# A change to a kernel

A Trainium2 kernel in raw Bass. Each change is traced through the code before it is run; then its result is given, and at the end why.

## The inputs

The reference program's inputs, by name, type and shape:

~~~text
x: float32 [4, 512, 128]
ctx_1024: float32 [4, 154, 128]
g_xattn: float32 [2]
g_ffn: float32 [2]
L0_xattn_Wq: float32 [128, 128]
L0_xattn_bq: float32 [128]
L0_xattn_Wk: float32 [128, 128]
L0_xattn_bk: float32 [128]
L0_xattn_Wv: float32 [128, 128]
L0_xattn_bv: float32 [128]
L0_xattn_Wo: float32 [128, 128]
L0_xattn_bo: float32 [128]
L0_ffn_w_gate: float32 [384, 128]
L0_ffn_w_up: float32 [384, 128]
L0_ffn_w_down: float32 [128, 384]
L1_xattn_Wq: float32 [128, 128]
L1_xattn_bq: float32 [128]
L1_xattn_Wk: float32 [128, 128]
L1_xattn_bk: float32 [128]
L1_xattn_Wv: float32 [128, 128]
L1_xattn_bv: float32 [128]
L1_xattn_Wo: float32 [128, 128]
L1_xattn_bo: float32 [128]
L1_ffn_wf: float32 [128, 128]
L1_ffn_uf: float32 [128, 128]
L1_ffn_bf: float32 [128]
L1_ffn_wi: float32 [128, 128]
L1_ffn_ui: float32 [128, 128]
L1_ffn_bi: float32 [128]
L1_ffn_wc: float32 [128, 128]
L1_ffn_uc: float32 [128, 128]
L1_ffn_bc: float32 [128]
L1_ffn_wo: float32 [128, 128]
L1_ffn_uo: float32 [128, 128]
L1_ffn_bo: float32 [128]
L1_ffn_in_c: float32 [128]
~~~

## The kernel

This version passes the check below. Parts that the changes do not touch are left out, as marked.

~~~python
from contextlib import ExitStack
import numpy as np
import concourse.bass as bass
from concourse import mybir
F32 = mybir.dt.float32
F32R = mybir.dt.float32r
I16 = mybir.dt.int16
U16 = mybir.dt.uint16
ALU = mybir.AluOpType
ACT = mybir.ActivationFunctionType
AX = mybir.AxisListType
P = 128
B, T, C = 4, 512, 128
TT = T // P
S = 154
H, D = 16, 8
G, J = 4, 4
NF = 3
TAIL0 = S - 32
OWN = P - TAIL0
SCALE = float(D) ** -0.5
EPS = 1e-5
NEG = -2.0 ** 126
QMAX = 32767.0
WMAX = 7.0
SMIN = 1e-12
NBLK = 36
PARTS = 4
SLOTS = 20
TILES = H + G
ROUNDS = 6
EARLY, LAST = 3, 13
PRING = 8
SRING = 2
MRING = 3
FRING = 7
WQ, WV, WO = 0, 1, 2
WL1 = 3
WF, UF, WI, UI, WC, UC, WOUT, UOUT = range(6, 14)
NW = 14
BQ, BF, BI, BC, INC, BK = 0, 2, 3, 4, 5, 6
NCOL = BK + 2 * G
RV, RO, RFO, RG = 0, 2, 4, 5
def max_units(layer):
    units = []
    for qt in range(TT):
        heads, keys = (J, P) if layer == 1 and qt == 0 else (J // 2, S)
        units += [(qt, h, heads, keys) for h in range(0, H, heads)]
    return units
UNITS = [max_units(0), max_units(1)]
def late(layer, b):
    return b == 0 or (layer == 1 and b == B - 1)
def units_at(layer, i, slot):
    n = len(UNITS[layer])
    share = lambda k: range(n * k // (EARLY + LAST), n * (k + 1) // (EARLY + LAST))
    taken = []
    if slot < LAST and 0 <= i + 1 < B:
        first = 0 if slot == 0 and late(layer, i + 1) else slot + EARLY
        taken += [(i + 1, u) for k in range(first, slot + EARLY + 1) for u in share(k)]
    if slot >= SLOTS - EARLY and i + 2 < B and not late(layer, i + 2):
        taken += [(i + 2, u) for u in share(slot - SLOTS + EARLY)]
    return taken
def units_before(n):
    return sum(len(UNITS[m // B]) for m in range(n))
PE_PLAN = [(1, "tail0", -1), (2, "tail1", -1), (4, "pre", 2), (6, "q", 2), (6, "round0", 0), (8, "wo", -1),
           (9, "round1", 0), (13, "round2", 0), (14, "top", 1), (15, "post", -1), (16, "state0", -1), (17, "step0", -1),
           (17, "round3", 0), (17, "state1", -1), (18, "step1", -1), (18, "state2", -1), (19, "step2", -1)]
ACT_PLAN = [(5, "pre", 2), (7, "q", 2), (14, "top", 1), (16, "post", -1), (17, "step0", -1), (18, "step1", -1),
            (19, "step2", -1)]
DVE_PLAN = [(0, "stat pre", 2), (3, "pre", 2), (3, "div0", -1), (4, "div1", -1), (5, "div2", -1), (6, "div3", -1),
            (7, "q", 2), (9, "wo", -1), (10, "stat post", -1), (13, "top", 1), (14, "post", -1), (16, "amax", -1),
            (19, "step", -1)]
MISC_USERS = ("wo", "pre", "q", "post", "top")
WEIGHTS_AT = (0, B, 3)
def planned(plan, layer, i, slot):
    for at, what, shift in plan:
        if at == slot and 0 <= i + shift < B and (i >= 0 or shift < 2) and (layer == 1 or not what.startswith(("step", "state"))) and (layer == 0 or what != "amax"):
            yield what, i + shift
def norm_order():
    order = []
    for layer in range(2):
        for i in range(-2, B + 1):
            order += [(kind, layer, b) for kind, b in (("pre", i + 2), ("post", i - 1)) if 0 <= b < B]
    return order
NORMS = norm_order()
norm_no = {name: k for k, name in enumerate(NORMS)}
def misc_plan():
    order = []
    for layer in range(2):
        order += [(what, layer, b) for b in range(2) for what in ("pre", "q")]
        for i in range(-1, B + 1):
            for slot in range(SLOTS):
                order += [(what, layer, b) for what, b in planned(PE_PLAN, layer, i, slot) if what in MISC_USERS]
                if (layer, i, slot) == WEIGHTS_AT:
                    order += [("w", 0), ("w", 1), ("w", 2)]
        if layer == 0:
            for k in range(5):
                order += [("gt", k), ("gb", k)]
    return order
def program(nc, x, w, wkr, ctxT, tailT, wffn, cols, rows, consts, out):
    with ExitStack() as ctx:
        def sb(name, shape, dt=F32):
            return ctx.enter_context(nc.sbuf_tensor("sb_" + name, shape, dt))
        def bank(name):
            return ctx.enter_context(nc.psum_tensor("ps_" + name, [P, 512], F32))
        def sem(name):
            return ctx.enter_context(nc.semaphore(name))
# ... lines 108 to 110 left out
        tail_sb = sb("tail", [P, B, P])
        wf_sb = sb("wf", [P, NBLK, 32])
        wabs = sb("wabs", [P, 3, NBLK])
        wkr_sb = sb("wkr", [P, 2, G, P])
        wfT = sb("wfT", [P, 9, C])
        cols_sb = sb("cols", [P, NCOL])
        lcols = sb("lcols", [P, 2 * G])
        hcols = sb("hcols", [P, NCOL])
        rows_sb = sb("rows", [P, 6, C])
        tg = sb("tg", [P, 4])
        bog = sb("bog", [P, 2, C])
        bvt = sb("bvt", [P, 2, C])
        consts_sb = sb("consts", [P, 3 * P + 35])
        ident = consts_sb[:, 0:P]
        cmask = consts_sb[:, P:3 * P + 32]
        own = consts_sb[:, 3 * P + 32:3 * P + 33]
        lowrow = consts_sb[:, 3 * P + 33:3 * P + 34]
        keyrow = consts_sb[:, 3 * P + 34:3 * P + 35]
        identr = sb("identr", [P, P], F32R)
        maskr = sb("maskr", [P, 2 * P + 32], F32R)
        maskM, maskT, maskE = maskr[:, 0:P], maskr[:, P:2 * P], maskr[:, 2 * P:2 * P + 32]
        ones = sb("ones", [P, P])
        stat6 = sb("stat6", [P, 4, TT, 6])
        mv = sb("mv", [P, 4, TT, 2])
# ... lines 135 to 140 left out
        KT = sb("KT", [P, B, G, P], F32R)
        V4 = sb("V4", [P, B, G, J, 32])
        VT = sb("VT", [P, B, G, 64])
        kf = sb("kf", [P, 2, 308])
        kh = sb("kh", [P, 2, 308], F32R)
# ... lines 146 to 150 left out
        amax = sb("amax", [P, 5, 12])
# ... lines 152 to 155 left out
        with ExitStack() as stretch:
            def sb_here(name, shape, dt=F32):
                return stretch.enter_context(nc.sbuf_tensor("sb_" + name, shape, dt))
# ... lines 159 to 172 left out
        with ExitStack() as stretch:
            def sb_here(name, shape, dt=F32):
                return stretch.enter_context(nc.sbuf_tensor("sb_" + name, shape, dt))
# ... lines 176 to 183 left out
        top = [bank(f"top{n}") for n in range(MRING)]
        pv = [bank(f"pv{n}") for n in range(2)]
        misc = bank("misc")
        fbank = score + top + pv
        ybank = score + pv
        kbank = score + top
        x_in = [sem(f"x_in{b}") for b in range(B)]
        w_in, small_in, k_in, tail_in, wl_in, wf_in = (
            sem(n) for n in ("w_in", "small_in", "k_in", "tail_in", "wl_in", "wf_in"))
        const_r = sem("const_r")
        gates = sem("gates")
        hcol_r, lcol_r = sem("hcol_r"), sem("lcol_r")
        bias_r = sem("bias_r")
        ones_r, half_r = sem("ones_r"), sem("half_r")
        q4_clear, kd_clear = sem("q4_clear"), sem("kd_clear")
# ... lines 199 to 201 left out
        kf_r, kh_r, k4_r = sem("kf_r"), sem("kh_r"), sem("k4_r")
# ... lines 203 to 243 left out
        def fill_misc(pe, name):
            if use[name] > 0:
                pe.wait_ge(*misc_read(misc_uses[use[name] - 1]))
        def weight(n):
            return wsb[:, n, :]
        @block.sync
        def _(sp):
            xd = x.rearrange("b (t p) c -> p b t c", p=P)
            sp.dma_start(xr[:, 0:TT, :], xd[:, 0]).then_inc(x_in[0], 16)
            sp.dma_start(wsb[:, 0:WL1, :], w[:, 0:WL1, :]).then_inc(w_in, 16)
            sp.dma_start(ctx_sb[:, :, :], ctxT).then_inc(k_in, 16)
            sp.dma_start(wkr_sb[:, :, :, :], wkr).then_inc(k_in, 16)
            sp.dma_start(tail_sb[:, :, :], tailT).then_inc(tail_in, 16)
            for b in range(1, B):
                sp.dma_start(xr[:, TT * b:TT * b + TT, :], xd[:, b]).then_inc(x_in[b], 16)
            sp.dma_start(wf_sb[:, :, :], wffn).then_inc(wf_in, 16)
            sp.dma_start(wsb[:, WL1:NW, :], w[:, WL1:NW, :]).then_inc(wl_in, 16)
            def queries(layer, b):
                n = B * layer + b
                sp.wait_ge(q4_clear, 3 * layer + min(b, 2) + 1)
                if n >= 3:
                    sp.wait_ge(score_r, TILES * (n - 2))
                for a, (src, ready) in enumerate(((qh, qh_r), (ql, ql_r), (qh, qh_r))):
                    sp.wait_ge(ready, n + 1)
                    sp.dma_start(Q4[n % 3][a:P:PARTS, :, :].bitcast(F32),
                                 src[:, n % 2, :].bitcast(F32)).then_inc(q_in[n % 3], 16)
            def tops(layer, b):
                n = B * layer + b
                sp.wait_ge(nmT_r, n + 1)
                for a in range(2):
                    sp.dma_start(Q4[n % 3][3 + PARTS * a:P:32, :, :].bitcast(F32),
                                 nmT[16 * a:16 * a + 16, n % 2, :].bitcast(F32)).then_inc(m_in[n % 3], 16)
            for layer in range(2):
                queries(layer, 0)
                queries(layer, 1)
                for i in range(-1, B + 1):
                    if 0 <= i and i + 2 < B:
                        queries(layer, i + 2)
                    if 0 <= i + 1 < B:
                        tops(layer, i + 1)
            od = out.rearrange("b (t p) c -> p b t c", p=P)
            for b in range(B):
                sp.wait_ge(out_r, b + 1)
                sp.dma_start(od[:, b], xr[:, TT * b:TT * b + TT, :]).then_inc(out_in, 16)
            sp.wait_ge(out_in, 16 * B)
        @block.gpsimd
        def _(pool):
            chained = [0]
            chain = ctx.enter_context(nc.semaphore("pool_chain"))
            def link(ins):
                chained[0] += 1
                ins.then_inc(chain, 1)
                pool.wait_ge(chain, chained[0])
            pool.memset(half[:, :], -0.5).then_inc(half_r, 1)
            def clear(layer):
                if layer == 1:
                    pool.wait_ge(o_r, B)
                    for b in range(3):
                        pool.memset(Q4[(B + b) % 3][:, :, :].bitcast(F32), 0.0).then_inc(q4_clear, 1)
                    pool.wait_ge(n3_r, B)
                for n in range(2):
                    pool.memset(Kd[n][:, :, :, :].bitcast(F32), 0.0).then_inc(kd_clear, 1)
            def keys_late():
                for g in range(G):
                    for part in range(2):
                        k = 2 * (G + g) + part
                        pool.wait_ge(kf_r, k + 1)
                        pool.wait_ge(kh_r, k + 1)
                        if k == 2 * G:
                            pool.wait_ge(score_r, TILES * B)
                        dst = K4[:, g, 2 * part:2 * part + 2, :].rearrange("p b s -> p (b s)")
                        pool.tensor_tensor(dst, kf[:, k % 2, :], kh[:, k % 2, :].bitcast(F32), ALU.subtract)\
                            .then_inc(k4_r, 1)
            def diagonal(layer, b):
                n = B * layer + b
                pool.wait_ge(top_r, units_before(n - 1))
                for j in range(J):
                    q = slice(32 * j, 32 * j + 32)
                    ins = pool.tensor_scalar(Kd[n % 2][q, :, j, :], K4[q, :, b, :].bitcast(F32), keyrow[q, 0:1], 1.0,
                                             ALU.mult, ALU.mult)
                    if j < J - 1:
                        link(ins)
                ins.then_inc(kd_r, 1)
                pool.wait_ge(kd_r, n + 1)
            def tail_keys(layer):
                pool.wait_ge(k4_r, 8 * layer + 8)
                for j in range(J):
                    q = slice(32 * j, 32 * j + 32)
                    ins = pool.tensor_copy(KT[q, :, :, 32 * j:32 * j + 32],
                                           K4[q, :, :, TAIL0:S].rearrange("p g b s -> p b g s"))
                    if j < J - 1:
                        link(ins)
                ins.then_inc(kt_r, 1)
                pool.wait_ge(kt_r, layer + 1)
# ... lines 338 to 353 left out
            def values(layer):
                V, E = V4, VT
                if layer == 1:
                    pool.wait_ge(pv_r, ROUNDS * B)
                pool.wait_ge(bias_r, 4)
                for t, bias, dst in ((0, rows_sb[:, RV + layer, :], V), (1, bvt[:, layer, :], E)):
                    pool.wait_ge(vf_r, 2 * layer + t + 1)
                    src = vf[:, t, :].rearrange("p (b g j d) -> p b g j d", b=B, g=G, j=J)
                    bias = bias.rearrange("p (g j d) -> p g j d", g=G, j=J)
                    for j in range(J):
                        for b in range(B):
                            if t == 0:
                                ins = pool.tensor_tensor(V[:, b, :, j, 16 * (j % 2):16 * (j % 2) + D], src[:, b, :, j, :],
                                                         bias[:, :, j, :], ALU.add)
                            else:
                                q = slice(32 * j, 32 * j + 32)
                                ins = pool.tensor_tensor(E[q, b, :, 16 * j:16 * j + D], src[q, b, :, j, :],
                                                         bias[q, :, j, :], ALU.add)
                                if (b, j) != (B - 1, J - 1):
                                    link(ins)
                    if t == 0:
                        link(ins)
                ins.then_inc(v_r, 1)
                pool.wait_ge(v_r, layer + 1)
# ... lines 378 to 389 left out
            def root(k):
                pool.wait_ge(mv_r, k + 1)
                pool.tensor_scalar(var[:, k % 4, :], mv[:, k % 4, :, 1], EPS, 1.0, ALU.add, ALU.mult).then_inc(var_r, 1)
                pool.wait_ge(var_r, k + 1)
                pool.tensor_tensor(rstd[:, k % 4, :], var[:, k % 4, :], half[:, :], ALU.pow).then_inc(rstd_r, 1)
# ... lines 395 to 419 left out
        def _(act):
            act.dma_start(consts_sb[:, :], consts).then_inc(small_in, 16)
            act.dma_start(cols_sb[:, :], cols).then_inc(small_in, 16)
            act.dma_start(rows_sb[:, :, :], rows.partition_broadcast(P)).then_inc(small_in, 16)
            act.wait_ge(small_in, 48)
            act.activation(tg[:, :], rows_sb[:, RG, 0:4], ACT.Tanh).then_inc(gates, 1)
            act.activation(hcols[:, :], cols_sb[:, :], ACT.Copy, scale=0.5).then_inc(hcol_r, 1)
            def copy_k(layer):
                for g in range(G):
                    for part in range(2):
                        k = 2 * (G * layer + g) + part
                        act.wait_ge(kmm, k + 1)
                        if k >= 2:
                            act.wait_ge(k4_r, k - 1)
                        col = G * layer + g
                        act.activation(kf[:, k % 2, :], kbank[k % len(kbank)][:, 0:308], ACT.Identity,
                                       bias=cols_sb[:, BK + col:BK + col + 1]).then_inc(kf_r, 1)
                        act.activation(kh[:, k % 2, :], kbank[k % len(kbank)][:, 0:308], ACT.Identity, bias=lcols[:, col:col + 1],
                                       scale=lowrow).then_inc(kh_r, 1)
            def copy_v(layer):
                for t in range(2):
                    act.wait_ge(vmm, 2 * layer + t + 1)
                    act.activation(vf[:, t, :], pv[t][:, :], ACT.Copy).then_inc(vf_r, 1)
            def diagonal(layer, b):
                n = B * layer + b
                act.wait_ge(k4_r, 8 * layer + 8)
                act.wait_ge(kd_clear, 2 * layer + n % 2 + 1)
                for j in range(J):
                    q = slice(32 * j, 32 * j + 32)
                    ins = act.activation(Kd[n % 2][q, :, j, :], K4[q, :, b, :].bitcast(F32), ACT.Copy, scale=keyrow[q, 0:1])
                ins.then_inc(kd_r, 1)
            def copy_normed(kind, layer, b):
                act.wait_ge(misc_full, use[kind, layer, b] + 1)
                if kind == "pre":
                    if (layer, b) != (0, 0):
                        act.wait_ge(qh_r, B * layer + b)
                    dst = xnT[:, :]
                else:
                    dst = pnT[:, b, :]
                    if layer == 1:
                        act.wait_ge(n16_r, B)
                act.activation(dst, misc[:, :], ACT.Copy).then_inc(xnT_r, 1)
            def copy_q(layer, b):
                n = B * layer + b
                act.wait_ge(misc_full, use["q", layer, b] + 1)
                if n >= 2:
                    act.wait_ge(q_in[(n - 2) % 3], 3 * 16 * ((n - 2) // 3 + 1))
                act.activation(qh[:, n % 2, :], misc[:, :], ACT.Identity,
                               bias=cols_sb[:, BQ + layer:BQ + layer + 1]).then_inc(qh_r, 1)
            def copy_top(layer, b):
                n = B * layer + b
                act.wait_ge(misc_full, use["top", layer, b] + 1)
                if n >= 2:
                    act.wait_ge(m_in[(n - 2) % 3], 2 * 16 * ((n - 2) // 3 + 1))
                act.activation(nmT[:, n % 2, :], misc[0:32, :], ACT.Copy).then_inc(nmT_r, 1)
            def exps(layer, b, t):
                k = TILES * (B * layer + b) + t
                act.wait_ge(score_r, k + 1)
                if k >= PRING:
                    m, old = divmod(k - PRING, TILES)
                    act.wait_ge(pv_r, ROUNDS * m + (old // 4 + 1 if old < H else ROUNDS))
                q0 = P if layer == 1 and t >= H else 0
                act.activation(pr[:, k % PRING, q0:T], score[k % SRING][:, q0:T], ACT.Exp, scale=SCALE).then_inc(exp_r, 1)
            def gate_of(b, k):
                act.wait_ge(gmm, 3 * b + k + 1)
                if b > 0:
                    act.wait_ge(c_r, b + 2)
                bias = (hcols[:, BF:BF + 1], hcols[:, BI:BI + 1], cols_sb[:, BC:BC + 1])[k]
                act.activation(gt[:, k, :], top[k][:, :], ACT.Tanh, bias=bias, scale=(0.5, 0.5, 1.0)[k]).then_inc(gt_r, 1)
            copy_normed("pre", 0, 0)
            copy_q(0, 0)
            act.wait_ge(lcol_r, 1)
            copy_k(0)
            for layer in range(2):
                if layer == 1:
                    diagonal(1, 0)
                    diagonal(1, 1)
                for b in range(1 - layer, 2):
                    copy_normed("pre", layer, b)
                    copy_q(layer, b)
                if layer == 0:
                    diagonal(0, 0)
                    copy_v(0)
                    diagonal(0, 1)
                    act.activation(identr[:, :], ident[:, :], ACT.Copy).then_inc(const_r, 1)
                    act.activation(maskr[:, :], cmask[:, :], ACT.Copy).then_inc(const_r, 1)
                for i in range(-1, B + 1):
                    for slot in range(SLOTS):
                        if 0 <= i < B and slot < TILES:
                            exps(layer, i, slot)
                        for what, b in planned(ACT_PLAN, layer, i, slot):
                            if what in ("pre", "post"):
# ... lines 512 to 523 left out
                if layer == 0:
                    for t in range(24):
                        act.wait_ge(fmm, t + 1)
                        dst = gf if t < 12 else uf
                        act.activation(dst[:, t % 12 // 3, t % 3, :], fbank[t % FRING][:, :], ACT.Copy).then_inc(fev, 1)
                        if t >= 20:
                            c = t - 20
# ... lines 531 to 548 left out
            for b in range(B):
                act.wait_ge(ymm, b + 1)
                act.activation(yt[:, b, :, :], ybank[b][:, :], ACT.Tanh).then_inc(y_r, 1)
        @block.tensor
        def _(pe):
            def keys(layer):
                for g in range(G):
                    for part in range(2):
                        k = 2 * (G * layer + g) + part
                        if k >= len(kbank):
                            pe.wait_ge(kh_r, k - len(kbank) + 1)
                        pe.matmul(kbank[k % len(kbank)][:, 0:308], wkr_sb[:, layer, g, :],
                                  ctx_sb[:, 2 * part:2 * part + 2, :], start=True, stop=True).then_inc(kmm, 1)
            def values(layer):
                pe.wait_ge(tail_in, 16)
                pe.wait_ge(w_in if layer == 0 else wl_in, 16)
                for t in range(2):
                    for b in range(B):
                        keys = (ctx_sb[:, b, 0:P], tail_sb[:, b, :])[t]
                        ins = pe.matmul(pv[t][:, P * b:P * b + P], keys, weight(WL1 * layer + WV), start=True, stop=True)
                    ins.then_inc(vmm, 1)
            def turn_normed(kind, layer, b):
                k = norm_no[kind, layer, b]
                pe.wait_ge(xn_r, k + 1)
                fill_misc(pe, (kind, layer, b))
                for t in range(TT):
                    ins = pe.transpose(misc[:, P * t:P * t + P], xn[:, kind == "post", t, :], ident[:, :])
                ins.then_inc(misc_full, 1)
            def project_q(layer, b):
                pe.wait_ge(xnT_r, norm_no["pre", layer, b] + 1)
                fill_misc(pe, ("q", layer, b))
                pe.matmul(misc[:, :], weight(WL1 * layer + WQ), xnT[:, :], start=True, stop=True).then_inc(misc_full, 1)
# ... lines 581 to 603 left out
            def turn_top(layer, b):
                n = B * layer + b
                pe.wait_ge(nms_r, n + 1)
                fill_misc(pe, ("top", layer, b))
                for t in range(TT):
                    ins = pe.transpose(misc[0:32, P * t:P * t + P],
                                       nms[:, t, :, :, :].rearrange("p a j g -> p (a j g)").bitcast(F32), ident[:, :])
                ins.then_inc(misc_full, 1)
# ... lines 612 to 653 left out
            def project_out(layer, b):
                n = B * layer + b
                pe.wait_ge(oT_r, n + 1)
                fill_misc(pe, ("wo", layer, b))
                for t in range(TT):
                    ins = pe.matmul(misc[:, P * t:P * t + P], oT[:, P * t:P * t + P], weight(WL1 * layer + WO),
                                    start=True, stop=True)
                ins.then_inc(misc_full, 1)
            def state(b, k):
                if k == 0:
                    pe.wait_ge(c_r, b + 2)
                    pe.wait_ge(top_red, units_before(min(B + b + 3, 2 * B)))
                if b > 0:
                    pe.wait_ge(gt_r, 3 * b - 2 + k)
                pe.matmul(top[k][:, :], weight((UF, UI, UC)[k]), cst[:, :], start=True, stop=False, skip_group_check=True)
            def step(b, k):
                if k == 0:
                    pe.wait_ge(xnT_r, norm_no["post", 1, b] + 1)
                pe.matmul(top[k][:, :], weight((WF, WI, WC)[k]), pnT[:, b, :], start=False, stop=True,
                          skip_group_check=True).then_inc(gmm, 1)
            def outputs_x(b):
                if b == 0:
                    pe.wait_ge(exp_r, 2 * TILES * B)
                if b == 2:
                    pe.wait_ge(pvx, 2 * 2 * B)
                pe.matmul(ybank[b][:, :], ones[0:1, :], rows_sb[0:1, RFO:RFO + 1, :].to_broadcast([1, TT, C]),
                          start=True, stop=False, skip_group_check=True)
                for t in range(TT):
                    pe.matmul(ybank[b][:, P * t:P * t + P], pnT[:, b, P * t:P * t + P], weight(WOUT),
                              start=False, stop=False, skip_group_check=True)
            def turn_weights():
                pe.wait_ge(wq_r, 1)
                for k in range(3):
                    fill_misc(pe, ("w", k))
                    for m in range(4 * k, min(4 * k + 4, 9)):
                        blk = wf_sb[:, 4 * m:4 * m + 4, :].rearrange("p a c -> p (a c)")
                        ins = pe.transpose(misc[:, P * (m % 4):P * (m % 4) + P], blk, ident[:, :])
                    ins.then_inc(misc_full, 1)
            def global_top(k):
                pe.wait_ge(amx_r, k + 1)
                fill_misc(pe, ("gt", k))
                pe.transpose(misc[0:1, 0:P], amx[:, k:k + 1], ident[:, :]).then_inc(misc_full, 1)
                pe.wait_ge(gtop_r, k + 1)
                fill_misc(pe, ("gb", k))
                pe.matmul(misc[:, 0:1], ones[0:1, :], gtop[0:1, k:k + 1], start=True, stop=True).then_inc(misc_full, 1)
            pe.wait_ge(small_in, 48)
            turn_normed("pre", 0, 0)
            pe.wait_ge(w_in, 16)
            project_q(0, 0)
            pe.wait_ge(k_in, 32)
            keys(0)
            for b in range(1, 2):
                turn_normed("pre", 0, b)
                project_q(0, b)
            values(0)
            for layer in range(2):
                for i in range(-1, B + 1):
                    for slot in range(SLOTS):
                        if 0 <= i < B and slot < TILES:
                            scores(layer, i, slot)
# ... lines 714 to 736 left out
                if layer == 0:
# ... lines 738 to 759 left out
                    for c in range(B):
                        pe.wait_ge(xod_r if c % 2 else xo_r, c // 2 + 1)
                        if c == 0:
                            pe.wait_ge(kh_r, 4 * G)
                        for t in range(TT):
                            for m in range(NF):
# ... lines 766 to 784 left out
        def _(dve):
            chained = [0]
            chain = ctx.enter_context(nc.semaphore("chain"))
            def link(ins):
                chained[0] += 1
                ins.then_inc(chain, 1)
                dve.wait_ge(chain, chained[0])
            def keys():
                for g in range(G):
                    for part in range(2):
                        k = 2 * g + part
                        dve.wait_ge(kf_r, k + 1)
                        dve.wait_ge(kh_r, k + 1)
                        dst = K4[:, g, 2 * part:2 * part + 2, :].rearrange("p b s -> p (b s)")
                        dve.tensor_tensor(dst, kf[:, k % 2, :], kh[:, k % 2, :].bitcast(F32), ALU.subtract)\
                           .then_inc(k4_r, 1)
            def weights():
                dve.wait_ge(wf_in, 16)
                link(dve.tensor_reduce(wabs[:, 0, :], wf_sb[:, :, :], AX.X, ALU.max, apply_absolute_value=True))
                link(dve.tensor_scalar(wabs[:, 1, :], wabs[:, 0, :], 1.0 / WMAX, SMIN, ALU.mult, ALU.max))
                link(dve.reciprocal(wabs[:, 2, :], wabs[:, 1, :]))
                wide = [P, NBLK, 32]
                link(dve.tensor_tensor(wn16[:, :, :], wf_sb[:, :, :],
                                       wabs[:, 2, :].unsqueeze(2).to_broadcast(wide), ALU.mult))
                link(dve.tensor_scalar(wn16[:, :, :], wn16[:, :, :], WMAX, -WMAX - 1.0, ALU.min, ALU.max))
                dve.tensor_tensor(wf_sb[:, :, :], wn16[:, :, :],
                                  wabs[:, 1, :].unsqueeze(2).to_broadcast(wide), ALU.mult).then_inc(wq_r, 1)
            def norm_stats(kind, layer, b):
                k = norm_no[kind, layer, b]
                if (kind, layer) == ("pre", 0):
                    dve.wait_ge(x_in[b], 16)
                elif kind == "pre":
                    dve.wait_ge(x2_r, b + 1)
                else:
                    dve.wait_ge(res_r, B * layer + b + 1)
                for t in range(TT):
                    ins = dve.bn_stats(stat6[:, k % 4, t, :], xr[:, TT * b + t, :])
                link(ins)
                for t in range(TT):
                    ins = dve.bn_aggr(mv[:, k % 4, t, :], stat6[:, k % 4, t, :])
                ins.then_inc(mv_r, 1)
            def norm(kind, layer, b):
                k = norm_no[kind, layer, b]
                dve.wait_ge(mv_r, k + 1)
                dve.wait_ge(rstd_r, k + 1)
                if B * layer + b > 0:
                    dve.wait_ge(xnT_r, norm_no[kind, (B * layer + b - 1) // B, (b - 1) % B] + 1)
                for t in range(TT):
                    ins = dve.tensor_scalar(xn[:, kind == "post", t, :], xr[:, TT * b + t, :], mv[:, k % 4, t, 0:1],
                                            rstd[:, k % 4, t:t + 1], ALU.subtract, ALU.mult)
                ins.then_inc(xn_r, 1)
            def normed_max(b):
                dve.wait_ge(xn_r, norm_no["post", 0, b] + 1)
                dve.tensor_reduce(amax[:, 0, b:b + 1], xn[:, 1, :, :], AX.XY, ALU.max,
                                  apply_absolute_value=True).then_inc(am_r, 1)
            def q_low(layer, b):
                n = B * layer + b
                dve.wait_ge(qh_r, n + 1)
                if n >= 2:
                    dve.wait_ge(q_in[(n - 2) % 3], 3 * 16 * ((n - 2) // 3 + 1))
                dve.scalar_tensor_tensor(out=ql[:, n % 2, :], in0=misc[:, :],
                                         scalar=cols_sb[:, BQ + layer:BQ + layer + 1],
                                         in1=qh[:, n % 2, :].bitcast(F32), op0=ALU.add,
                                         op1=ALU.subtract).then_inc(ql_r, 1)
            def take_top(layer, b, u):
                k = units_before(B * layer + b) + u
                qt, h0, heads, keys = UNITS[layer][u]
                dve.wait_ge(top_r, k + 1)
                dve.tensor_reduce(nm[:, qt, h0:h0 + heads],
                                  top[k % MRING][:, 0:keys * heads].rearrange("p (h k) -> p h k", h=heads),
                                  AX.X, ALU.max, negate=True).then_inc(top_red, 1)
            def split_top(layer, b):
                n = B * layer + b
                dve.wait_ge(top_red, units_before(n + 1))
                src = nm[:, :, :].rearrange("p t (g j) -> p t j g", g=G)
                part = [nms[:, :, a, :, :] for a in range(2)]
                if n > 0:
                    dve.wait_ge(nmT_r, n)
                dve.tensor_copy(part[0], src).then_inc(nmh_r, 1)
                dve.wait_ge(nmh_r, n + 1)
                dve.tensor_tensor(part[1], src, part[0].bitcast(F32), ALU.subtract).then_inc(nms_r, 1)
            def divide(layer, b, part):
                n = B * layer + b
                if part < 2:
                    dve.wait_ge(pv_r, ROUNDS * n + 5 + part)
                    dve.transpose(oq[:, part, :, :, :].rearrange("p k e r -> p (k e r)"), pv[part][:, :]).then_inc(pvx, 1)
                elif part == 2:
                    dve.wait_ge(pvx, 2 * n + 2)
                    link(dve.reciprocal(orc[:, :, :, :].rearrange("p a k e -> p (a k) e"),
                                        oq[:, :, :, :, D].rearrange("p a k e -> p (a k) e")))
                    for a in range(2):
                        ins = dve.tensor_tensor(oc[:, :, a, :, :], oq[:, a, :, :, 0:D],
                                                orc[:, a, :, :].unsqueeze(3).to_broadcast([P, T // 32, 2, D]), ALU.mult)
                    ins.then_inc(oc_r, 1)
                else:
                    dve.wait_ge(oc_r, n + 1)
                    if n > 0:
                        dve.wait_ge(misc_full, use["wo", (n - 1) // B, (n - 1) % B] + 1)
                    dve.transpose(oT[:, :], oc[:, :, :, :, :].rearrange("p k a e d -> p (k a e d)")).then_inc(oT_r, 1)
            def residual(layer, b):
                n = B * layer + b
                dve.wait_ge(misc_full, use["wo", layer, b] + 1)
                dve.wait_ge(xg_r, n + 1)
                dve.scalar_tensor_tensor(out=xr[:, TT * b:TT * b + TT, :].rearrange("p t c -> p (t c)"),
                                         in0=misc[:, :], scalar=tg[:, layer:layer + 1],
                                         in1=xg[:, n % 2, :, :].rearrange("p t c -> p (t c)"),
                                         op0=ALU.mult, op1=ALU.add).then_inc(res_r, 1)
# ... lines 892 to 903 left out
            def part_max(k, n_parts):
                dve.wait_ge(am_r, am_count[k])
                dve.tensor_reduce(amx[:, k:k + 1], amax[:, k, 0:n_parts], AX.X, ALU.max).then_inc(amx_r, 1)
            def full_max(k):
                dve.wait_ge(misc_full, use["gt", k] + 1)
                dve.tensor_reduce(gtop[0:1, k:k + 1], misc[0:1, 0:P], AX.X, ALU.max).then_inc(gtop_r, 1)
            def factors(src, to, constant, aps):
                while True:
                    first, second = constant, aps[0] if aps else None
                    constant, aps = (aps[1] if len(aps) > 1 else None), aps[2:]
                    ins = dve.tensor_scalar(to, src, first, second, ALU.mult, *((ALU.mult,) if second is not None else ()))
                    if constant is None:
                        return ins
                    link(ins)
                    src = to
            def scale_of(k, raw=1.0, aps=()):
                dve.wait_ge(gtop_r, k + 1)
                dve.wait_ge(misc_full, use["gb", k] + 1)
                factors(misc[:, 0:1], sc[:, k, 0:1], raw, aps).then_inc(smax_r, 1)
                dve.wait_ge(smax_r, k + 1)
                link(dve.tensor_scalar(sc[:, k, 1:2], sc[:, k, 0:1], 1.0 / QMAX, SMIN, ALU.mult, ALU.max))
                link(dve.reciprocal(sc[:, k, 2:3], sc[:, k, 1:2]))
                src, constant = (sc[:, k, 1:2], 0.5) if k == 1 else (sc[:, k, 2:3], raw)
                factors(src, sc[:, k, 3:4], constant, aps).then_inc(sc_r, 1)
                dve.wait_ge(sc_r, k + 1)
            def ffn():
                flat = lambda t, c: t[:, c, :, :].rearrange("p m t -> p (m t)")
                def whole_max(k, c, src):
                    dve.tensor_reduce(amax[:, k, c:c + 1], flat(src, c), AX.X, ALU.max,
                                      apply_absolute_value=True).then_inc(am_r, 1)
                def absmax(k, t, src):
                    dve.wait_ge(fev, t + 1)
                    dve.tensor_reduce(amax[:, k, t % 12:t % 12 + 1], src[:, t % 12 // 3, t % 3, :], AX.X, ALU.max,
                                      apply_absolute_value=True).then_inc(am_r, 1)
# ... lines 938 to 990 left out
                        dve.tensor_scalar(flat(gf, c), flat(g16, c), sc[:, 4, 1:2], None, ALU.mult).then_inc(xod_r, 1)
                for c in range(B):
                    dve.wait_ge(dmm, c + 1)
                    xc = xr[:, TT * c:TT * c + TT, :].rearrange("p t c -> p (t c)")
                    dve.scalar_tensor_tensor(out=xc, in0=fbank[c][:, :], scalar=tg[:, 2:3], in1=xc,
                                             op0=ALU.mult, op1=ALU.add).then_inc(x2_r, 1)
                    if c < 2:
                        norm_stats("pre", 1, c)
                        norm("pre", 1, c)
                    if c == 2:
                        q_low(1, 0)
                q_low(1, 1)
            am_count = {0: 4, 1: 16, 2: 28, 3: 32, 4: 36}
# ... lines 1004 to 1007 left out
            norm("pre", 0, 0)
            dve.wait_ge(small_in, 48)
            dve.tensor_scalar(lcols[:, :], cols_sb[:, BK:BK + 2 * G], lowrow, None, ALU.mult).then_inc(lcol_r, 1)
            dve.wait_ge(gates, 1)
            for n in range(2):
                dve.tensor_scalar(bog[:, n, :], rows_sb[:, RO + n, :], tg[:, n:n + 1], None, ALU.mult).then_inc(bias_r, 1)
            for n in range(2):
                dve.tensor_scalar(bvt[:, n, :], rows_sb[:, RV + n, :], own[:, 0:1], None, ALU.mult).then_inc(bias_r, 1)
            norm_stats("pre", 0, 1)
            q_low(0, 0)
            keys()
            norm("pre", 0, 1)
            q_low(0, 1)
            for layer in range(2):
                for i in range(-1, B + 1):
                    for slot in range(SLOTS):
                        for b, u in units_at(layer, i, slot):
                            take_top(layer, b, u)
                        for what, b in planned(DVE_PLAN, layer, i, slot):
                            if what.startswith("stat"):
                                norm_stats(what[5:], layer, b)
                            elif what.startswith("div"):
                                divide(layer, b, int(what[3]))
                            elif what == "wo":
                                residual(layer, b)
                            elif what in ("pre", "post"):
                                norm(what, layer, b)
# ... lines 1035 to 1042 left out
                        if layer == 0 and i == B - 1 and slot == 16:
                            weights()
                    if layer == 0 and i == B - 1:
                        dve.tensor_scalar(cst[:, :].rearrange("p (t c) -> p t c", c=P),
                                          ones[:, :].unsqueeze(1).to_broadcast([P, TT, P]),
                                          cols_sb[:, INC:INC + 1], 2.0, ALU.mult, ALU.mult).then_inc(c_r, 1)
                        dve.wait_ge(wl_in, 16)
                        for wu in (UF, UI, UC, UOUT):
                            ins = dve.tensor_scalar(wsb[:, wu, :], wsb[:, wu, :], 0.5, None, ALU.mult)
                        ins.then_inc(c_r, 1)
                if layer == 0:
                    ffn()
            for b in range(B):
# ... lines 1056 to 1058 left out
                dve.scalar_tensor_tensor(out=xb, in0=yb, scalar=tg[:, 3:4], in1=xb,
                                         op0=ALU.mult, op1=ALU.add).then_inc(out_r, 1)
_WEIGHTS = ["L0_xattn_Wq", "L0_xattn_Wv", "L0_xattn_Wo", "L1_xattn_Wq", "L1_xattn_Wv", "L1_xattn_Wo",
            "L1_ffn_wf", "L1_ffn_uf", "L1_ffn_wi", "L1_ffn_ui", "L1_ffn_wc", "L1_ffn_uc", "L1_ffn_wo",
            "L1_ffn_uo"]
def constants():
    a = np.arange(P)
    ident = np.eye(P)
    top = np.where(a[None, :] > a[:, None], NEG, 0.0)
    main = np.where(a[:, None] > a[None, :], NEG, 0.0)
    tail = np.where((a % 32)[:, None] > np.arange(32)[None, :] + OWN, NEG, 0.0)
    own = (a % 32 >= OWN)[:, None]
    low = (a % PARTS == 2)[:, None]
    key = (a % PARTS < 3)[:, None]
    return np.concatenate([ident, top, main, tail, own, low, key], axis=1).astype(np.float32)
def kernel(**inputs):
    import concourse.bacc as bacc
    from concourse.bass_utils import run_bass_kernel_spmd
    order = np.arange(C).reshape(G, J, D).transpose(1, 2, 0).reshape(-1)
    turned = []
    for name in _WEIGHTS:
        t = np.asarray(inputs[name]).T
        turned.append(t[:, order] if name.endswith("Wq") else t)
    wkr = np.zeros((C, 2, G, J, 32), np.float32)
    bkr = np.ones((J, 32, 2, G), np.float32)
    for n in range(2):
        wk = np.asarray(inputs[f"L{n}_xattn_Wk"]).T.reshape(C, G, J, D)
        bk = np.asarray(inputs[f"L{n}_xattn_bk"]).reshape(G, J, D)
        for part in range(3):
            wkr[:, n, :, :, part::PARTS] = wk
            bkr[:, part::PARTS, n, :] = bk.transpose(1, 2, 0)
    ctx = np.asarray(inputs["ctx_1024"]).transpose(2, 0, 1)
    tail = np.zeros((C, B, 4, 32), np.float32)
    tail[:, :, :, OWN:] = ctx[:, :, None, P:]
    wffn = [np.asarray(inputs[f"L0_ffn_w_{n}"]).reshape(NF, P, C).transpose(1, 0, 2).reshape(P, -1) for n in ("gate", "up")]
    wffn.append(np.asarray(inputs["L0_ffn_w_down"]))
    cols = [np.asarray(inputs[f"{n}"])[order] for n in ("L0_xattn_bq", "L1_xattn_bq")]
    cols += [np.asarray(inputs[f"L1_ffn_{n}"]) for n in ("bf", "bi", "bc", "in_c")]
    gates = np.zeros(C, np.float32)
    gates[0:2], gates[2:4] = inputs["g_xattn"], inputs["g_ffn"]
    rows = [np.asarray(inputs[n]) for n in ("L0_xattn_bv", "L1_xattn_bv", "L0_xattn_bo", "L1_xattn_bo", "L1_ffn_bo")]
    arrays = {
        "x": np.asarray(inputs["x"]),
        "w": np.stack(turned, axis=1),
        "wkr": wkr.reshape(C, 2, G, P),
        "ctxT": ctx,
        "tailT": tail.reshape(C, B, P),
        "wffn": np.concatenate(wffn, axis=1).reshape(P, NBLK, 32),
        "cols": np.concatenate([np.stack(cols, axis=1), bkr.reshape(P, 2 * G)], axis=1),
        "rows": np.stack(rows + [gates], axis=0),
        "consts": constants(),
    }
    arrays = {k: np.ascontiguousarray(v) for k, v in arrays.items()}
    nc = bacc.Bacc("TRN2", target_bir_lowering=False, num_devices=1)
    args = [nc.dram_tensor(k, v.shape, F32, kind="ExternalInput").ap() for k, v in arrays.items()]
    out = nc.dram_tensor("out", (B, T, C), F32, kind="ExternalOutput").ap()
    program(nc, *args, out)
    result = run_bass_kernel_spmd(nc, [arrays], core_ids=[0])
    return result.results[0]["out"]
~~~

## The check

Each version is built for the chip and then run in the instruction-level simulator with its race detector on. The run must end, and the outputs must be finite and agree with the reference within bounds. A version can fail by a data race, a semaphore race, a deadlock, NaN or inf, wrong values, a read of memory that it has not written, or a refusal by the build. The simulator fills memory that was never written with NaN and refuses most reads of bytes that still belong to an earlier tile.

## Change 1, to the kernel above

~~~diff
--- before.py
+++ after.py
@@ -72,9 +72,11 @@
             (19, "step", -1)]
 MISC_USERS = ("wo", "pre", "q", "post", "top")
 WEIGHTS_AT = (0, B, 3)
+def ahead(layer):
+    return 1 + layer
 def planned(plan, layer, i, slot):
     for at, what, shift in plan:
-        if at == slot and 0 <= i + shift < B and (i >= 0 or shift < 2) and (layer == 1 or not what.startswith(("step", "state"))) and (layer == 0 or what != "amax"):
+        if at == slot and i + shift in range(ahead(layer) if shift == 2 else 0, B) and (layer == 1 or not what.startswith(("step", "state"))) and (layer == 0 or what != "amax"):
             yield what, i + shift
 def norm_order():
     order = []
@@ -87,7 +89,7 @@
 def misc_plan():
     order = []
     for layer in range(2):
-        order += [(what, layer, b) for b in range(2) for what in ("pre", "q")]
+        order += [(what, layer, b) for b in range(ahead(layer)) for what in ("pre", "q")]
         for i in range(-1, B + 1):
             for slot in range(SLOTS):
                 order += [(what, layer, b) for what, b in planned(PE_PLAN, layer, i, slot) if what in MISC_USERS]
@@ -97,7 +99,7 @@
             for k in range(5):
                 order += [("gt", k), ("gb", k)]
     return order
-def program(nc, x, w, wkr, ctxT, tailT, wffn, cols, rows, consts, out):
+def program(nc, x, w, wkr, ctxT, tailT, wffn, cols, rows, consts, masks, out):
     with ExitStack() as ctx:
         def sb(name, shape, dt=F32):
             return ctx.enter_context(nc.sbuf_tensor("sb_" + name, shape, dt))
@@ -120,12 +122,12 @@
         tg = sb("tg", [P, 4])
         bog = sb("bog", [P, 2, C])
         bvt = sb("bvt", [P, 2, C])
-        consts_sb = sb("consts", [P, 3 * P + 35])
+        consts_sb = sb("consts", [P, P + 3])
         ident = consts_sb[:, 0:P]
-        cmask = consts_sb[:, P:3 * P + 32]
-        own = consts_sb[:, 3 * P + 32:3 * P + 33]
-        lowrow = consts_sb[:, 3 * P + 33:3 * P + 34]
-        keyrow = consts_sb[:, 3 * P + 34:3 * P + 35]
+        own = consts_sb[:, P:P + 1]
+        lowrow = consts_sb[:, P + 1:P + 2]
+        keyrow = consts_sb[:, P + 2:P + 3]
+        cmask = sb("cmask", [P, 2 * P + 32])
         identr = sb("identr", [P, P], F32R)
         maskr = sb("maskr", [P, 2 * P + 32], F32R)
         maskM, maskT, maskE = maskr[:, 0:P], maskr[:, P:2 * P], maskr[:, 2 * P:2 * P + 32]
@@ -188,8 +190,8 @@
         ybank = score + pv
         kbank = score + top
         x_in = [sem(f"x_in{b}") for b in range(B)]
-        w_in, small_in, k_in, tail_in, wl_in, wf_in = (
-            sem(n) for n in ("w_in", "small_in", "k_in", "tail_in", "wl_in", "wf_in"))
+        w_in, small_in, k_in, tail_in, wl_in, wf_in, mask_in = (
+            sem(n) for n in ("w_in", "small_in", "k_in", "tail_in", "wl_in", "wf_in", "mask_in"))
         const_r = sem("const_r")
         gates = sem("gates")
         hcol_r, lcol_r = sem("hcol_r"), sem("lcol_r")
@@ -252,12 +254,14 @@
             sp.dma_start(xr[:, 0:TT, :], xd[:, 0]).then_inc(x_in[0], 16)
             sp.dma_start(wsb[:, 0:WL1, :], w[:, 0:WL1, :]).then_inc(w_in, 16)
             sp.dma_start(ctx_sb[:, :, :], ctxT).then_inc(k_in, 16)
-            sp.dma_start(wkr_sb[:, :, :, :], wkr).then_inc(k_in, 16)
+            sp.dma_start(wkr_sb[:, 0, :, :], wkr[:, 0]).then_inc(k_in, 16)
             sp.dma_start(tail_sb[:, :, :], tailT).then_inc(tail_in, 16)
             for b in range(1, B):
                 sp.dma_start(xr[:, TT * b:TT * b + TT, :], xd[:, b]).then_inc(x_in[b], 16)
             sp.dma_start(wf_sb[:, :, :], wffn).then_inc(wf_in, 16)
             sp.dma_start(wsb[:, WL1:NW, :], w[:, WL1:NW, :]).then_inc(wl_in, 16)
+            sp.dma_start(wkr_sb[:, 1, :, :], wkr[:, 1]).then_inc(wl_in, 16)
+            sp.dma_start(cmask[:, :], masks).then_inc(mask_in, 16)
             def queries(layer, b):
                 n = B * layer + b
                 sp.wait_ge(q4_clear, 3 * layer + min(b, 2) + 1)
@@ -274,10 +278,10 @@
                     sp.dma_start(Q4[n % 3][3 + PARTS * a:P:32, :, :].bitcast(F32),
                                  nmT[16 * a:16 * a + 16, n % 2, :].bitcast(F32)).then_inc(m_in[n % 3], 16)
             for layer in range(2):
-                queries(layer, 0)
-                queries(layer, 1)
+                for b in range(ahead(layer)):
+                    queries(layer, b)
                 for i in range(-1, B + 1):
-                    if 0 <= i and i + 2 < B:
+                    if ahead(layer) <= i + 2 < B:
                         queries(layer, i + 2)
                     if 0 <= i + 1 < B:
                         tops(layer, i + 1)
@@ -307,7 +311,7 @@
                 for g in range(G):
                     for part in range(2):
                         k = 2 * (G + g) + part
-                        pool.wait_ge(kf_r, k + 1)
+                        pool.wait_ge(kf_r, k - 2 * G + 1)
                         pool.wait_ge(kh_r, k + 1)
                         if k == 2 * G:
                             pool.wait_ge(score_r, TILES * B)
@@ -432,8 +436,9 @@
                         if k >= 2:
                             act.wait_ge(k4_r, k - 1)
                         col = G * layer + g
-                        act.activation(kf[:, k % 2, :], kbank[k % len(kbank)][:, 0:308], ACT.Identity,
-                                       bias=cols_sb[:, BK + col:BK + col + 1]).then_inc(kf_r, 1)
+                        if layer == 1:
+                            act.activation(kf[:, k % 2, :], kbank[k % len(kbank)][:, 0:308], ACT.Identity,
+                                           bias=cols_sb[:, BK + col:BK + col + 1]).then_inc(kf_r, 1)
                         act.activation(kh[:, k % 2, :], kbank[k % len(kbank)][:, 0:308], ACT.Identity, bias=lcols[:, col:col + 1],
                                        scale=lowrow).then_inc(kh_r, 1)
             def copy_v(layer):
@@ -494,14 +499,15 @@
                 if layer == 1:
                     diagonal(1, 0)
                     diagonal(1, 1)
-                for b in range(1 - layer, 2):
-                    copy_normed("pre", layer, b)
-                    copy_q(layer, b)
+                    for b in range(ahead(1)):
+                        copy_normed("pre", 1, b)
+                        copy_q(1, b)
                 if layer == 0:
                     diagonal(0, 0)
                     copy_v(0)
                     diagonal(0, 1)
                     act.activation(identr[:, :], ident[:, :], ACT.Copy).then_inc(const_r, 1)
+                    act.wait_ge(mask_in, 16)
                     act.activation(maskr[:, :], cmask[:, :], ACT.Copy).then_inc(const_r, 1)
                 for i in range(-1, B + 1):
                     for slot in range(SLOTS):
@@ -552,16 +558,18 @@
         @block.tensor
         def _(pe):
             def keys(layer):
+                if layer == 1:
+                    pe.wait_ge(wl_in, 32)
                 for g in range(G):
                     for part in range(2):
                         k = 2 * (G * layer + g) + part
                         if k >= len(kbank):
-                            pe.wait_ge(kh_r, k - len(kbank) + 1)
+                            pe.wait_ge(k4_r if layer == 0 else kh_r, k - len(kbank) + 1)
                         pe.matmul(kbank[k % len(kbank)][:, 0:308], wkr_sb[:, layer, g, :],
                                   ctx_sb[:, 2 * part:2 * part + 2, :], start=True, stop=True).then_inc(kmm, 1)
             def values(layer):
                 pe.wait_ge(tail_in, 16)
-                pe.wait_ge(w_in if layer == 0 else wl_in, 16)
+                pe.wait_ge(w_in if layer == 0 else wl_in, 32)
                 for t in range(2):
                     for b in range(B):
                         keys = (ctx_sb[:, b, 0:P], tail_sb[:, b, :])[t]
@@ -702,9 +710,6 @@
             project_q(0, 0)
             pe.wait_ge(k_in, 32)
             keys(0)
-            for b in range(1, 2):
-                turn_normed("pre", 0, b)
-                project_q(0, b)
             values(0)
             for layer in range(2):
                 for i in range(-1, B + 1):
@@ -793,11 +798,12 @@
                 for g in range(G):
                     for part in range(2):
                         k = 2 * g + part
-                        dve.wait_ge(kf_r, k + 1)
                         dve.wait_ge(kh_r, k + 1)
                         dst = K4[:, g, 2 * part:2 * part + 2, :].rearrange("p b s -> p (b s)")
-                        dve.tensor_tensor(dst, kf[:, k % 2, :], kh[:, k % 2, :].bitcast(F32), ALU.subtract)\
-                           .then_inc(k4_r, 1)
+                        dve.scalar_tensor_tensor(out=dst, in0=kbank[k % len(kbank)][:, 0:308],
+                                                 scalar=cols_sb[:, BK + g:BK + g + 1],
+                                                 in1=kh[:, k % 2, :].bitcast(F32), op0=ALU.add,
+                                                 op1=ALU.subtract).then_inc(k4_r, 1)
             def weights():
                 dve.wait_ge(wf_in, 16)
                 link(dve.tensor_reduce(wabs[:, 0, :], wf_sb[:, :, :], AX.X, ALU.max, apply_absolute_value=True))
@@ -994,7 +1000,7 @@
                     xc = xr[:, TT * c:TT * c + TT, :].rearrange("p t c -> p (t c)")
                     dve.scalar_tensor_tensor(out=xc, in0=fbank[c][:, :], scalar=tg[:, 2:3], in1=xc,
                                              op0=ALU.mult, op1=ALU.add).then_inc(x2_r, 1)
-                    if c < 2:
+                    if c < ahead(1):
                         norm_stats("pre", 1, c)
                         norm("pre", 1, c)
                     if c == 2:
@@ -1016,8 +1022,6 @@
             norm_stats("pre", 0, 1)
             q_low(0, 0)
             keys()
-            norm("pre", 0, 1)
-            q_low(0, 1)
             for layer in range(2):
                 for i in range(-1, B + 1):
                     for slot in range(SLOTS):
@@ -1025,7 +1029,8 @@
                             take_top(layer, b, u)
                         for what, b in planned(DVE_PLAN, layer, i, slot):
                             if what.startswith("stat"):
-                                norm_stats(what[5:], layer, b)
+                                if (what, b) != ("stat pre", 1):
+                                    norm_stats(what[5:], layer, b)
                             elif what.startswith("div"):
                                 divide(layer, b, int(what[3]))
                             elif what == "wo":
@@ -1046,7 +1051,7 @@
                         dve.tensor_scalar(cst[:, :].rearrange("p (t c) -> p t c", c=P),
                                           ones[:, :].unsqueeze(1).to_broadcast([P, TT, P]),
                                           cols_sb[:, INC:INC + 1], 2.0, ALU.mult, ALU.mult).then_inc(c_r, 1)
-                        dve.wait_ge(wl_in, 16)
+                        dve.wait_ge(wl_in, 32)
                         for wu in (UF, UI, UC, UOUT):
                             ins = dve.tensor_scalar(wsb[:, wu, :], wsb[:, wu, :], 0.5, None, ALU.mult)
                         ins.then_inc(c_r, 1)
@@ -1070,7 +1075,7 @@
     own = (a % 32 >= OWN)[:, None]
     low = (a % PARTS == 2)[:, None]
     key = (a % PARTS < 3)[:, None]
-    return np.concatenate([ident, top, main, tail, own, low, key], axis=1).astype(np.float32)
+    return tuple(np.concatenate(parts, axis=1).astype(np.float32) for parts in ((ident, own, low, key), (top, main, tail)))
 def kernel(**inputs):
     import concourse.bacc as bacc
     from concourse.bass_utils import run_bass_kernel_spmd
@@ -1106,7 +1111,8 @@
         "wffn": np.concatenate(wffn, axis=1).reshape(P, NBLK, 32),
         "cols": np.concatenate([np.stack(cols, axis=1), bkr.reshape(P, 2 * G)], axis=1),
         "rows": np.stack(rows + [gates], axis=0),
-        "consts": constants(),
+        "consts": constants()[0],
+        "masks": constants()[1],
     }
     arrays = {k: np.ascontiguousarray(v) for k, v in arrays.items()}
     nc = bacc.Bacc("TRN2", target_bir_lowering=False, num_devices=1)
~~~

### Trace

1. The diff, hunk by hunk.
- `ahead(layer)` gives 1 and 2; `planned` admits a shift of 2 only for batches in `range(ahead(layer), B)`, also at i = -1. `misc_plan` follows.
- `program` gains `masks`; `consts_sb` shrinks to P + 3 columns; `cmask` becomes its own buffer of 288 columns; new semaphore `mask_in`.
- The sync queue loads `wkr_sb[:, 0]` on `k_in`, later `wkr_sb[:, 1]` on `wl_in` and `cmask` on `mask_in`; `queries` follows `ahead`.
- `keys_late` waits `kf_r` at k - 2G + 1; `copy_k` writes `kf` only in layer 1.
- ScalarE drops the layer 0, b = 1 copies and waits `mask_in` before `maskr`.
- TensorE: `keys(1)` waits `wl_in` 32; `keys(0)` reuses a bank on `k4_r`; `values` waits for 32; the b = 1 turn and projection are dropped before `values(0)`.
- VectorE: `keys` reads `kbank` directly; `norm("pre", 0, 1)` and `q_low(0, 1)` go; "stat pre" for b = 1 is skipped in the loop; `wl_in` is waited at 32.
- Host: `constants` returns two arrays.

2. Plan change. At layer 0, i = -1, i + 2 = 1 lies in `range(1, 4)`, so slot 3 plans DVE "pre" for b = 1, slot 4 the PE turn, slot 5 the ScalarE copy, slots 6 and 7 the "q" work. At layer 0, i = 0 gives b = 2, and i = 1 gives b = 3. At layer 1, i = -1 gives 1, outside `range(2, 4)`, so nothing is added. Is the statistic for b = 1 made twice or not at all? `norm_stats("pre", 0, 1)` remains in the prologue, and the loop skips `("stat pre", 1)`; layer 1 has b = 1 only through `ffn`, where `c < ahead(1)` covers 0 and 1. One each, matching `NORMS`.

3. Constants. `cmask` has 2P + 32 = 288 columns and `masks` has P + P + 32 = 288; `consts` has P + 3 = 131, as the buffer does. The order `(ident, own, low, key)` matches columns P, P + 1, P + 2. The reader of `cmask` is preceded by `act.wait_ge(mask_in, 16)`, and one DMA supplies 16. The dictionary order ends "consts", "masks", as the signature does. Space is a net zero in columns (419 before, 131 + 288 after).

4. New VectorE key form. `kbank = score + top` has 2 + 3 = 5 banks.
- k = 0: PE writes bank 0 and raises `kmm` to 1; ScalarE writes `kh[:, 0]` and raises `kh_r` to 1; VectorE waits `kh_r` 1 and reads bank 0. `kh_r` follows `kmm`, so the matmul data is there.
- k = 2: ScalarE waits `k4_r` 1 before it overwrites `kh[:, 0]`, which VectorE read at k = 0.
- k = 5: PE waits `k4_r` 1, that is, VectorE finished with bank 0; ScalarE finished earlier, since `k4_r` 1 followed `kh_r` 1.
- k = 7: PE waits `k4_r` 3, freeing bank 2.
Could ScalarE and VectorE read one bank at once? VectorE enters bank k only after ScalarE's single read there has completed, because it waits `kh_r` k + 1; layer 0 has no second `kf` read. ScalarE then goes on to another bank. The operand rule also holds: only `in0` is in PSUM, `in1` and the pointer scalar are SBUF, all starting in partition 0. `cols_sb` is covered by `dve.wait_ge(small_in, 48)`.

5. `kf_r` counts. Layer 0 no longer increments it. `keys_late` begins at k = 8 and waits for 1, and at k = 15 for 8; layer 1 of `copy_k` supplies 8 increments. VectorE's `dve.wait_ge(kf_r, k + 1)` was removed too, so no orphan remains there.

6. Load semaphores. `k_in` still receives two DMAs: `ctx_sb` and `wkr_sb[:, 0]`, so `pe.wait_ge(k_in, 32)` is met and covers both. `wl_in` now receives two: `wsb[:, WL1:NW]` and `wkr_sb[:, 1]`, total 32. `keys(1)` waits `wl_in` 32; VectorE's gate weights wait 32 as well. These full totals fit the rule in the Trainium skill's "DMA: Bandwidth & Descriptors" that only the full count shows that all data landed.

7. `values`. The new line is `pe.wait_ge(w_in if layer == 0 else wl_in, 32)`. How does it parse? The conditional expression is the first argument and 32 is the second, so the threshold of 32 applies to both layers. For layer 1 it is `wl_in` at 32, which is reachable. For layer 0 it is `w_in` at 32. Who increments `w_in`? The printed sync block has one line: `sp.dma_start(wsb[:, 0:WL1, :], w[:, 0:WL1, :]).then_inc(w_in, 16)`. The ScalarE prologue's DMAs go to `small_in`, and the other loads go to `x_in`, `k_in`, `tail_in`, `wf_in`, `wl_in` and `mask_in`. The sum for `w_in` is 16. The sync block is printed whole, and its loads are the only weight loads.

8. Can anything satisfy it from a left-out part? The passing code waited `w_in` at 16 both before `project_q(0, 0)` and in `values`, and the diff adds no increment of `w_in`. A second increment hidden in the left-out lines would be odd beside that; no printed line gives one. The count therefore stops at 16.

9. Follow the queue. TensorE runs `turn_normed("pre", 0, 0)`, waits `w_in` 16, `project_q(0, 0)`, `k_in` 32, `keys(0)`. The last bank wait in `keys(0)` is k = 7 on `k4_r` 3. Is that reachable? VectorE reaches `keys()` after `q_low(0, 0)`, which needs `qh_r` 1 from ScalarE's `copy_q(0, 0)`, issued before `copy_k(0)`. ScalarE waits `lcol_r` 1, which VectorE raises before `q_low`. So `keys(0)` completes. Then `values(0)`: `tail_in` reaches 16, and the next wait, `w_in` 32 against 16, never ends.

10. Who else stops. `vmm` stays at 0, so ScalarE stops in `copy_v(0)` at `act.wait_ge(vmm, 1)`. The mask copy lies after it. Pool's value assembly needs `vf_r` and stops. VectorE finishes `keys()`, enters the loop and may run `norm("pre", 0, 1)`: its `xnT_r` wait of 1 is met. It then lacks any `top_r`. The sync queue waits for `nmT_r` 1. No output leaves.

11. Is a race met before the stall? The accesses completed earlier are those of steps 4 and 6. `xn[:, 0]` is rewritten by VectorE only after `xnT_r` 1, which follows TensorE's turn. `misc` is read by `q_low(0, 0)` and by `copy_q(0, 0)`; ScalarE's read raises `qh_r` before VectorE reads. `xr` for b = 1 is behind `x_in[1]`. None is open. The bodies of `scores`, `misc_read` and `biased` are left out, but they do not stand between the start and this wait.

12. Weighing. The remaining changes close on their counts. The stall in `values(0)` is certain on every schedule, since 16 is the greatest value of `w_in`, and nothing found precedes it. The forecast is a hang in which TensorE waits for `w_in` to reach 32.

Verdict before the run: it deadlocks (chance of passing: 2 in 100).

### Result

The version deadlocked.

~~~text
DeadlockException: Deadlock detected!
simulate(): machine quiescent with 63 timeline(s) still parked — deadlock:
  core 0 I-1319: parked on SemWait { wait: SyncWait { sync_type: semaphore, id: 104, ant_name: Some("w_in"), wait_mode: sem_ge_imm, wait_value: Some(32), wait_reg: None }, receive_overhead_ns: 29 }
  core 0 I-210: parked on SemWait { wait: SyncWait { sync_type: semaphore, id: 130, ant_name: Some("vf_r"), wait_mode: sem_ge_imm, wait_value: Some(1), wait_reg: None }, receive_overhead_ns: 35 }
[cut]
~~~

## Trying a fix

Step 7 found this fault: the threshold 32 in `values` applies to both layers. The message's `w_in` wait for 32 is TensorE's in `values(0)`, where one DMA supplies 16; the `vf_r` wait for 1 is Pool's, behind it. Layer 0 needs 16, layer 1 needs 32.

~~~diff
--- before.py
+++ after.py
@@ -570,5 +570,5 @@
             def values(layer):
                 pe.wait_ge(tail_in, 16)
-                pe.wait_ge(w_in if layer == 0 else wl_in, 32)
+                pe.wait_ge(*((w_in, 16) if layer == 0 else (wl_in, 32)))
                 for t in range(2):
                     for b in range(B):
~~~

The starred pair gives `w_in` 16 in layer 0 and `wl_in` 32 in layer 1, both reachable totals, so `values(0)` proceeds and no count or space changes. The risk is a second fault behind the stall: the deferred "pre" and "q" of batch 1 in the loop, the bank reuse between `keys(0)` and later writers of `top`, or a wait in a left-out line. The printed counts close, which favours a pass. Chance of passing: 77 in 100.

The patched version passed the check.

The run confirms that `w_in` at 16 in layer 0 and `wl_in` at 32 in layer 1 are enough in the simulator; the patched version was not run on a chip. The patch cures the fault and gives up nothing of the change. "Pool's" for the `vf_r` wait of 1 is a guess in part, since the calls in Pool's queue are left out. No other printed place has the same slip.

## Why change 1 failed

The deciding rule is that a wait's threshold must be a total that its own semaphore reaches; it comes from the code's counts. Before the change each semaphore had one DMA for this wait, so 16 suited both branches. The repair gives each branch its full total, which is what the Trainium skill's "DMA: Bandwidth & Descriptors" asks for before the data may be read.

A chip would be harmed too: the wait can never be met there either, so the kernel would hang (not run).

The trace in hindsight. The forecast was right. Step 7 decided it, by parsing the conditional and adding up `w_in`; step 9 placed the stall after `keys(0)`.

Recounted: five banks in `kbank`, 8 `kf_r` increments in layer 1, 419 columns before and after, `k4_r` 3 at k = 7.

Step 10 is false in two places. It says "The sync queue waits for `nmT_r` 1", but at i = -1 the changed condition `ahead(layer) <= i + 2 < B` calls `queries(0, 1)` before `tops(0, 0)`. That call needs `qh_r` 2, which comes from a copy planned after `copy_v(0)`, so the sync queue cannot reach the wait for `nmT_r`. It also lets VectorE run `norm("pre", 0, 1)`: that norm is planned at slot 3, while `units_at(0, -1, 0)` already gives units at slot 0, so VectorE parks first in `take_top` on `top_r` 1.

Step 11 is false where it keeps `misc_read` out of the way: `project_q(0, 0)` calls `fill_misc` before the stalled wait. Its use number is likely 1, the place of this use in `misc_plan`, and then `misc_read` is called. It is also false where it says that the accesses completed earlier are those of steps 4 and 6: VectorE's writes of `lcols`, `bog` and `bvt`, for example, come before the stall and are in neither step. None of these errors changes the forecast.

Step 8 judged left-out lines by likelihood; the message settles that `w_in` did not reach 32. The passing run of the patched version settles that the other changes get through the check together, though no run tested each of them alone.

To carry over. When the increments of a semaphore or the threshold of a wait change, and the wait chooses its semaphore by a conditional, total the increments of each branch's semaphore and check that the threshold goes with the branch.
